# A change to a kernel

A Trainium2 kernel in raw Bass for eight cores. Each change is traced through the code before it is run; then its result is given, and at the end why.

## The inputs

From the reference program:

~~~python
kernel_name = 'mk_vit_tower_d1_tok_img768_r4_8f8e4e'
~~~

The reference program's inputs, by name, type and shape, before any split over the cores:

~~~text
x: float32 [64, 3, 224, 224]
L0_tok_W: float32 [192, 768]
L0_tok_b: float32 [192]
L0_attn_qkv_w: float32 [576, 192]
L0_attn_proj_w: float32 [192, 192]
L0_attn_proj_b: float32 [192]
L0_attn_rpe_w: float32 [16, 8]
L0_ffn_w_fc_sh: float32 [192, 192]
L0_ffn_w_proj_sh: float32 [192, 192]
L0_ffn_w1: float32 [8, 192, 192]
L0_ffn_w2: float32 [8, 192, 192]
L0_ffn_router_w: float32 [8, 192]
L0_ffn_balance_bias: float32 [8]
~~~

## The kernel

This version passes the check below. Parts that the changes do not touch are left out, as marked.

~~~python
import numpy as np
import concourse.bass as bass
from concourse import mybir
from concourse.alu_op_type import AluOpType as ALU
from contextlib import ExitStack
CORES = 8
IMAGES, CHANNELS, SIDE = 64, 3, 224
GRID = 14
PATCH = SIDE // GRID
TOKENS = GRID * GRID
C = 192
HEADS = 12
HD = C // HEADS
EXPERTS = 8
EPS = 1e-5
PAIRS = IMAGES // 2 // CORES
HALF = TOKENS // 2
TILES = 4
PT = 2 * TOKENS
# ... lines 20 to 25 left out
NEAR = 3
VD = C + HEADS * NEAR
HID = (EXPERTS + 1) * C
HT = (HID + 127) // 128
RT = EXPERTS * C // 128
SHARED = HT - RT
SHARED_ORDER = [*reversed(range(RT, HT))]
LAST_ROWS = HID - 128 * (HT - 1)
UNITS = 2 * HEADS // 2
OGROUPS = 2 * GROUPS
PROB_BUFS, HID_BUFS = 4, 8
# ... lines 37 to 46 stand in the diff
SLOTS = PAIRS * UNITS + Y_AT + 1
LN1_AT, XN_AT, XT_AT, PROJ_BIAS_AT = 2, 3, 5, 5
QK_AT, V_AT = (8, 10, 11), (9, 3)
QK_FIRST_AT, SELECTORS_AT, PATCHES_FROM = (0, 1), (1, 2), 3
EARLY_RESULTS = (6,)
PATCHES_AT = {PATCHES_FROM + TILES * (n - 2) + t: (n, t) for n in range(2, PAIRS) for t in range(TILES)}
H_RAW_AT = {PATCHES_FROM + TILES * (n - 2) + 2 * b + 1: (n, b) for n in range(2, PAIRS) for b in range(2)}
IDLE_FROM = (UNITS + min(SECOND_AT)) // UNITS
LOW_CHI, LOW_HD, LOW_EXPERT, LOW_HEAD = range(4)
def buckets():
    alpha, beta, gamma = 1.9, 3.8, 15.2
    at = np.stack(np.meshgrid(np.arange(GRID), np.arange(GRID), indexing="ij"), -1).reshape(-1, 2).astype(np.float64)
    far = np.round(np.sqrt(((at[:, None] - at[None]) ** 2).sum(-1)))
    log = np.minimum(np.round(alpha + np.log(np.maximum(far, 1e-09) / alpha) / np.log(gamma / alpha) * (beta - alpha)), beta)
    b = np.where(far <= alpha, np.round(far).astype(np.int64), log.astype(np.int64))
    return b - b.min()
def window(half, bucket):
    b = buckets()[half * HALF:(half + 1) * HALF]
    cols = np.nonzero((b == bucket).any(0))[0]
    return int(cols.min()), int(cols.max()) + 1
def unit(U):
    return U // UNITS, U % UNITS // (HEADS // 2), U % (HEADS // 2)
def planned(table, S):
    return [(f, n) for f in reversed(range(PAIRS)) for n in table.get(S - UNITS * (f + 1), ())]
def qk_due(S):
    if S in QK_FIRST_AT:
        return [(0, QK_FIRST_AT.index(S) + 1)]
    return [((S - at) // UNITS + 1, g) for g, at in enumerate(QK_AT)
            if (S - at) % UNITS == 0 and 1 <= (S - at) // UNITS + 1 < PAIRS]
def has_short_products(S):
    p, s = divmod(S, UNITS)
    chain = IDLE_FROM <= p <= PAIRS and s in (INV_T_AT, SPREAD_AT, SPREAD_AT + 1, PROJ_AT, X2T_AT, HIDDEN_AT, ROUTE_AT)
    coming = p >= IDLE_FROM and (qk_due(S) or p + 1 < PAIRS and s in (V_AT[0], XT_AT))
    return bool(chain or coming or IDLE_FROM <= p < PAIRS and s == V_AT[1])
# ... lines 81 to 87 stand in the diff
    return sum(not by_vector(g, n) for g in range(f + 1) for n in range(i if g == f else RT))
def hid_at(f, i):
    return (RT * f + i) % HID_BUFS
def vit_kernel(nc, a, out):
    f32 = mybir.dt.float32
    f32r = mybir.dt.float32r
    u32 = mybir.dt.uint32
    ACT = mybir.ActivationFunctionType
    AX = mybir.AxisListType
    ctx = ExitStack()
    with ctx:
        def sb(name, shape, dt=f32):
            return ctx.enter_context(nc.sbuf_tensor(name, shape, dt))
        def sem(name):
            return ctx.enter_context(nc.semaphore(name))
# ... lines 103 to 112 left out
        masks = sb("masks", [HALF, 2, NEAR, TOKENS], mybir.dt.uint8)
        ident = sb("ident", [128, 128])
        selectors = sb("selectors", [SLOT + 2 * HEADS, RT * 128], f32r)
# ... lines 116 to 132 left out
        probs_rows = sb("probs", [128, PROB_BUFS, 2, 2, TOKENS])
        neg_max = sb("neg_max", [HALF, PROB_BUFS, 2, 2])
        prob_sum = sb("prob_sum", [HALF, 2, TILES, HEADS])
        inv_sum = sb("inv_sum", [HALF, TILES, 2, HEADS])
        probs_t = sb("probs_t", [HALF, 2, 2 * TOKENS])
        probs_th = sb("probs_th", [HALF, 2, 2, 2 * TOKENS], f32r)
        probs_tl = sb("probs_tl", [HALF, 2, 2, 2 * TOKENS], f32r)
# ... lines 140 to 154 left out
        probs = probs_rows[0:HALF]
        y = x[:].rearrange("q t k c -> q (t k c)")[0:HALF, 0:TILES * C].rearrange("q (t c) -> q t c", t=TILES)
        diff = v_raw[:, :, C:VD]
        logits_t = high[:].bitcast(f32)[LAST_ROWS:LAST_ROWS + EXPERTS, :]
        comb_t, inv_t = gates_t[0:2 * EXPERTS, :], gates_t[SLOT:SLOT + 2 * HEADS, :]
        expert_sel = selectors[0:2 * EXPERTS, :].rearrange("q (j n) -> q j n", j=RT)
# ... lines 161 to 163 left out
        bank = [ctx.enter_context(nc.psum_tensor(f"bank{i}", [128, 512], f32)) for i in range(8)]
        SCORE, PROBT, OUT, FC, GATE, Y = (0, 1), 2, 3, 4, 5, (6, 7)
        TOK = (FC, GATE)
        w_tok_in, norm_w_in, attn_w_in, masks_raw_in, fc_w_in, late_w_in = (
            sem("w_tok_in"), sem("norm_w_in"), sem("attn_w_in"), sem("masks_raw_in"), sem("fc_w_in"), sem("late_w_in"))
        x_in = [sem(f"x_in_{t}") for t in range(TILES)]
        masks_ready, fc_high_ready, fc_low_ready, selectors_ready = (
            sem("masks_ready"), sem("fc_high_ready"), sem("fc_low_ready"), sem("selectors_ready"))
        warm_in, constants_set = sem("warm_in"), sem("constants_set")
        weights_split, bias_w_ready, bias_w_in = sem("weights_split"), sem("bias_w_ready"), sem("bias_w_in")
        tok_ready, h_raw_in, h_ready, h_pb_ready = sem("tok_ready"), sem("h_raw_in"), sem("h_ready"), sem("h_pb_ready")
        stats_ready, moments_ready, var_ready, rstd_ready, xn_written, xn_ready = (
            [sem(name + which) for which in ("_1", "_2")]
            for name in ("stats_ready", "moments_ready", "var_ready", "rstd_ready", "xn_written", "xn_ready"))
# ... lines 178 to 185 stand in the diff
        inv_half, inv_ready, invt_ready, inv_high_in, inv_in = (
            sem("inv_half"), sem("inv_ready"), sem("invt_ready"), sem("inv_high_in"), sem("inv_in"))
        inv_spread, o_normed = sem("inv_spread"), sem("o_normed")
        proj_ready, h2_ready = sem("proj_ready"), sem("h2_ready")
        x2t_ready, x2t_high_in, x2t_in, logits_in, logits_ready, exp_ready = (
            sem("x2t_ready"), sem("x2t_high_in"), sem("x2t_in"), sem("logits_in"), sem("logits_ready"), sem("exp_ready"))
        routing = sem("routing")
        comb_ready, combt_ready, comb_high_in, combt_in = (
            sem("comb_ready"), sem("combt_ready"), sem("comb_high_in"), sem("combt_in"))
        gated_ready = sem("gated_ready")
        shared_ready, shared_relu, shared_hid = sem("shared_ready"), sem("shared_relu"), sem("shared_hid")
        fc_ready, gate_ready, gate_in, r_ready, squared, hid_by_pool, hid_by_vector, hid_used = (
            sem("fc_ready"), sem("gate_ready"), sem("gate_in"), sem("r_ready"), sem("squared"), sem("hid_by_pool"),
            sem("hid_by_vector"), sem("hid_used"))
        y_ready, y_in, y_stored = sem("y_ready"), sem("y_in"), sem("y_stored")
        fc_raw = hid[:].rearrange("q j t -> q (j t)")[:, 0:2 * HT * 128].rearrange("q (c n) -> q c n", c=2)
        qk_raw = probs_rows[:].rearrange("q a b c t -> q (a b c t)")[:, 0:4 * GROUPS * 128].rearrange("q (c n) -> q c n", c=2)
        SELECTOR_COLS = RT * 128 // 2
        selectors_raw = [t[0:SLOT + 2 * HEADS].rearrange("q t c -> q (t c)")[:, 0:SELECTOR_COLS] for t in (h[:, PAIRS - 2], h[:, PAIRS - 1])]
        masks_raw = [o[0:HALF].rearrange("q g t -> q (g t)")[:, 2 * VD:2 * VD + NEAR * TOKENS],
                     probs_t[:].rearrange("q j t -> q (j t)")[:, 0:NEAR * TOKENS]]
# ... lines 207 to 214 left out
                      (k_far[:], a["k_far"]), (w_vd_in[:, :, 0:C], a["w_v"])]
        mask_loads = [(masks_raw[half], a["masks"][:, half]) for half in range(2)]
        late_loads = [(b_proj[:], a["b_proj"])]
        late_loads += [(selectors_raw[i], a["selectors"][:, i * SELECTOR_COLS:(i + 1) * SELECTOR_COLS]) for i in range(2)]
        late_loads += [(expert_no[:], a["expert_no"]), (w_proj[:], a["w_proj"]), (b_rt[:], a["b_rt"]), (w_out[:], a["w_out"])]
        def plain(ap):
            return ap.bitcast(f32)
# ... lines 222 to 234 stand in the diff
            return (GATE, OUT)[i % 2] if spread_out(f, i) else GATE
        def hidden_done(engine, n):
            f, i = divmod(n, RT)
            if by_vector(f, i):
                engine.wait_ge(hid_by_vector, n + 1 - relus(f, i + 1))
            else:
                engine.wait_ge(hid_by_pool, relus(f, i + 1))
        def hid_buffer_free(engine, f, i):
            g, before = divmod(RT * f + i - HID_BUFS, RT)
            if g >= 0 and before == RT - 1:
                engine.wait_ge(y_ready, 2 * g + 2)
            elif g >= 0:
                engine.wait_ge(hid_used, (RT - 1) * g + before + 1)
# ... lines 248 to 276 left out
        def _(pool):
# ... lines 278 to 282 left out
            for half in range(2):
                pool.tensor_copy(masks[:, half].rearrange("q m t -> q (m t)"), masks_raw[half]).then_inc(masks_ready, 1)
# ... lines 285 to 287 left out
            def token_bias(q, b):
                pool.wait_ge(h_raw_in, 2 * (q - 1) + b + 1)
                pool.wait_ge(norm_w_in, 16 * len(norm_loads))
                tiles = h[:, q, 2 * b:2 * b + 2, :]
                pool.tensor_tensor(tiles, tiles, b_tok[:].to_broadcast([HALF, 2, C]), ALU.add).then_inc(h_ready, 1)
# ... lines 293 to 296 left out
            def v_low(q, b):
                pool.wait_ge(v_high_in, 2 * q + b + 1)
                for e in range(4):
                    at = v[:, 2 * b:2 * b + 2, e::4, :]
                    last = pool.tensor_tensor(
                        at[:, :, :, e * SLOT + HD:(e + 1) * SLOT],
                        v_raw[:, 2 * b:2 * b + 2, 0:C].rearrange("q t (g e d) -> q t g e d", e=4, d=HD)[:, :, :, e, :],
                        plain(at[:, :, :, e * SLOT:e * SLOT + HD]), ALU.subtract)
# ... lines 305 to 318 left out
            def gated_square(f, i):
                if by_vector(f, i):
                    return
                tile = hid[:, hid_at(f, i), :]
                pool.wait_ge(r_ready, relus(f, i + 1))
                pool.tensor_tensor(tile, tile, tile, ALU.mult).then_inc(squared, 1)
                pool.wait_ge(gate_in, RT * f + i + 1)
                pool.wait_ge(squared, relus(f, i + 1))
                pool.tensor_tensor(tile, tile, gate[:, i % 2, :], ALU.mult).then_inc(hid_by_pool, 1)
# ... lines 328 to 334 left out
                    pool.wait_ge(probs_high_ready, U + 1)
                pool.tensor_tensor(probs_tl[:, U % 2, jt, :], probs_t[:, jt, :],
                                   plain(probs_th[:, U % 2, jt, :]), ALU.subtract).then_inc(probs_low_ready, 1)
            inverse_std(0, 0)
            token_bias(1, 0)
            v_low(0, 0)
            token_bias(1, 1)
# ... lines 342 to 356 stand in the diff
                    selectors_rounded(SELECTORS_AT.index(S))
                if S in H_RAW_AT:
                    token_bias(*H_RAW_AT[S])
                if q < PAIRS and s == LN1_AT:
                    inverse_std(0, q)
                if p < PAIRS and s == V_AT[1]:
                    v_low(p, 1)
# ... lines 364 to 373 left out
        def _(act):
            def fc_high(j):
                cols = slice(j * 128, (j + 1) * 128)
                act.wait_ge(fc_w_in, 16)
                nc.scalar.copy(w_fc[:, 0, :, cols], fc_raw[:, :, cols]).then_inc(fc_high_ready, 1)
            def h_raw(q, b):
# ... lines 380 to 382 left out
                nc.scalar.copy(h[:, q, 2 * b:2 * b + 2, :],
                               bank[TOK[b]][0:HALF, 0:2 * C].rearrange("q (t c) -> q t c", t=2)).then_inc(h_raw_in, 1)
            def xt_out(q):
                for c in range(2):
                    act.wait_ge(xt_ready, 2 * q + c + 1)
                    nc.scalar.copy(xt[:, 0, :] if c == 0 else high[:], bank[xt_banks(q)[c]][:, 0:PT]).then_inc(xt_high_in, 1)
            def qk_high(q, g):
                act.wait_ge(qk_ready, 2 * GROUPS * q + 2 * g + 1)
                nc.scalar.copy(q_high[:, g, :], bank[qk_banks(q, g)[0]][:, 0:PT]).then_inc(qk_high_in, 1)
                act.wait_ge(qk_ready, 2 * GROUPS * q + 2 * g + 2)
                nc.scalar.activation(k[:, 0, g, :], bank[qk_banks(q, g)[1]][:, 0:PT], ACT.Identity,
                                     bias=k_far[:, 0:1]).then_inc(qk_high_in, 1)
            def v_out(q, b):
                act.wait_ge(v_ready, 2 * q + b + 1)
                before = UNITS * (q - 1) + UNITS // 2 * (b + 1)
                if q:
                    act.wait_ge(max_ready, 2 * before)
                    act.wait_ge(pv_done, before)
                source = bank[v_bank(q, b)][0:HALF, 0:2 * VD].rearrange("q (t c) -> q t c", t=2)
                nc.scalar.copy(v_raw[:, 2 * b:2 * b + 2, :], source).then_inc(v_raw_in, 1)
                for e in range(4):
# ... lines 404 to 422 stand in the diff
            def probst_out(U, jt):
                act.wait_ge(probst_ready, 2 * U + jt + 1)
                if jt == 0:
                    if U >= 2:
                        act.wait_ge(pv_done, U - 1)
                    nc.scalar.copy(probs_th[:, U % 2, jt, :], bank[PROBT][0:HALF, 0:PT])
                if U >= 1:
                    act.wait_ge(probs_low_ready, 2 * (U - 1) + jt + 1)
                nc.scalar.copy(probs_t[:, jt, :], bank[PROBT][0:HALF, 0:PT]).then_inc(probst_in, 1)
            def o_out(U):
                pair, img, hp = unit(U)
                act.wait_ge(pv_done, U + 1)
                if pair:
                    act.wait_ge(proj_ready, 2 * pair)
                nc.scalar.copy(o[:, hp // 2, img * TOKENS:(img + 1) * TOKENS], bank[OUT][:, 0:TOKENS]).then_inc(o_in, 1)
            def shared_out(f):
                for n in range(SHARED):
                    rows = rows_of(SHARED_ORDER[n])
                    act.wait_ge(shared_ready, SHARED * f + n + 1)
                    if n == 0:
                        nc.scalar.copy(logits_t, bank[chain_banks(f)[0]][LAST_ROWS:LAST_ROWS + EXPERTS, 0:PT]).then_inc(logits_in, 1)
                    nc.scalar.activation(hid[0:rows, HID_BUFS + n, :], bank[chain_banks(f)[n]][0:rows, 0:PT],
                                         ACT.Relu).then_inc(shared_relu, 1)
            def tile_out(f, i):
                if not by_vector(f, i):
                    act.wait_ge(fc_ready, RT * f + i + 1)
                    hid_buffer_free(act, f, i)
                    nc.scalar.activation(hid[:, hid_at(f, i), :], bank[fc_bank(f, i)][:, 0:PT], ACT.Relu).then_inc(r_ready, 1)
                act.wait_ge(gate_ready, RT * f + i + 1)
                if RT * f + i >= 2:
                    hidden_done(act, RT * f + i - 2)
                nc.scalar.copy(gate[:, i % 2, :], bank[gate_bank(f, i)][:, 0:PT]).then_inc(gate_in, 1)
            act.wait_ge(attn_w_in, 16 * len(attn_loads))
            h_raw(1, 0)
            xt_out(0)
# ... lines 458 to 464 stand in the diff
                chain = 0 <= f < PAIRS
                def outputs():
# ... lines 467 to 483 stand in the diff
                                         bank[coming_banks(p)[1]][0:HALF, PT:PT + TILES * EXPERTS], ACT.Exp, scale=-1.0).then_inc(exp_ready, 1)
                for pair, g in qk_due(S):
                    qk_high(pair, g)
                if chain and s == INV_T_AT:
                    act.wait_ge(invt_ready, f + 1)
                    nc.scalar.copy(high[0:2 * HEADS, :], bank[chain_banks(f)[0]][0:2 * HEADS, 0:PT]).then_inc(inv_high_in, 1)
                if p < PAIRS and s == V_AT[1]:
                    v_out(p, 1)
                if q < PAIRS and s == V_AT[0]:
                    v_out(q, 0)
                if q < PAIRS and s == XT_AT:
                    xt_out(q)
                if chain and s == X2T_AT:
                    for c in range(2):
                        act.wait_ge(x2t_ready, 2 * f + c + 1)
# ... lines 499 to 510 stand in the diff
                    fc_high(S)
                if s == PROJ_AT:
                    outputs()
                if chain and s == GATES_AT:
                    act.wait_ge(combt_ready, f + 1)
                    nc.scalar.copy(high[0:2 * EXPERTS, :], bank[GATE][0:2 * EXPERTS, 0:PT]).then_inc(comb_high_in, 1)
        @block.vector
        def _(dve):
            def value_weights():
                for c in range(2):
                    dve.wait_ge(bias_w_ready, c + 1)
                    nc.vector.tensor_copy(w_vd_in[:, c, C:VD], bank[Y[c]][:, 0:HEADS * NEAR]).then_inc(bias_w_in, 1)
# ... lines 523 to 538 left out
            def normalise_end(which, n, src):
# ... lines 540 to 542 left out
                elif n:
# ... lines 544 to 567 left out
            def qk_low(q, g):
                n = 2 * GROUPS * q + 2 * g
                dve.wait_ge(qk_high_in, n + 1)
                stack(queries[:, g, :], q_high[:, g, :], bank[qk_banks(q, g)[0]][:, 0:PT], LOW_HD).then_inc(qk_in, 1)
                dve.wait_ge(qk_high_in, n + 2)
                dve.wait_ge(qk_in, n + 1)
                nc.vector.scalar_tensor_tensor(out=k[:, 1, g, :], in0=bank[qk_banks(q, g)[1]][:, 0:PT], scalar=k_far[:, 0:1],
# ... lines 575 to 583 stand in the diff
                    for half in range(2):
                        lo, hi = window(half, m)
# ... lines 586 to 598 stand in the diff
                dve.wait_ge(o_in, OGROUPS * f + GROUPS + g + 1)
                nc.vector.tensor_tensor(o[:, g, :], bank[chain_banks(f)[g % 2]][:, 0:PT], o[:, g, :], ALU.mult).then_inc(o_normed, 1)
            def h2_from(f):
                for b in range(2):
                    dve.wait_ge(proj_ready, 2 * f + b + 1)
                    dve.wait_ge(h_pb_ready, f + 1)
                    rows = h[:, f, 2 * b:2 * b + 2, :]
# ... lines 606 to 612 left out
            def route(f):
# ... lines 614 to 638 left out
                then(nc.vector.tensor_reduce(weight_sum[:, 0], kept[:, 1], AX.X, ALU.add))
# ... lines 640 to 642 left out
                for copy in range(2):
                    nc.vector.tensor_tensor(comb[:, :, copy, :], kept[:, 1],
                                            weight_sum[:, 2].unsqueeze(2).to_broadcast([HALF, TILES, EXPERTS]),
                                            ALU.mult).then_inc(comb_ready, 1)
            def gated_square(f, i):
                value, tile = bank[fc_bank(f, i)][:, 0:PT], hid[:, hid_at(f, i), :]
                dve.wait_ge(fc_ready, RT * f + i + 1)
                dve.wait_ge(gate_in, RT * f + i + 1)
                hid_buffer_free(dve, f, i)
                nc.vector.scalar_tensor_tensor(out=tile, in0=value, scalar=0.0, in1=gate[:, i % 2, :],
                                               op0=ALU.max, op1=ALU.mult).then_inc(gated_ready, 1)
                dve.wait_ge(gated_ready, RT * f + i + 1 - relus(f, i + 1))
                nc.vector.tensor_tensor(tile, value, tile, ALU.mult).then_inc(hid_by_vector, 1)
            def y_out(f):
                for b in range(2):
# ... lines 658 to 660 left out
                    nc.vector.tensor_tensor(y[:, 2 * b:2 * b + 2, :],
                                            bank[Y[b]][0:HALF, 0:2 * C].rearrange("q (t c) -> q t c", t=2),
# ... lines 663 to 682 left out
            value_weights()
            xt_stacks(0)
            qk_low(0, 0)
            dve.wait_ge(masks_ready, 2)
            for S in range(SLOTS):
                p, s = divmod(S, UNITS)
                f, q = p - 1, p + 1
# ... lines 690 to 695 stand in the diff
                    for pair, g in qk_due(S):
                        qk_low(pair, g)
                    if chain and s == INV_T_AT:
                        dve.wait_ge(inv_high_in, f + 1)
                        stack(inv_t, high[0:2 * HEADS, :], bank[chain_banks(f)[0]][0:2 * HEADS, 0:PT], LOW_HEAD,
                              2 * HEADS).then_inc(inv_in, 1)
                    if chain and s == SPREAD_AT:
                        o_norm(f, 0)
                        o_norm(f, 1)
                    if chain and s == SPREAD_AT + 1:
                        o_norm(f, 2)
                    if q < PAIRS and s == XT_AT:
                        xt_stacks(q)
                    if chain and s == X2T_AT:
                        x2t_stacks(f)
                if S in QK_FIRST_AT or s in EARLY_RESULTS:
# ... lines 712 to 718 stand in the diff
                        gated_square(*tile)
                if S not in QK_FIRST_AT and s not in EARLY_RESULTS:
                    short_results()
                if chain and s == GATES_AT:
                    dve.wait_ge(comb_high_in, f + 1)
                    stack(comb_t, high[0:2 * EXPERTS, :], bank[GATE][0:2 * EXPERTS, 0:PT], LOW_EXPERT,
                          2 * EXPERTS).then_inc(combt_in, 1)
                if chain and s == INV_AT:
                    dve.wait_ge(probs_ready, 2 * UNITS * (f + 1))
                    nc.vector.reciprocal(inv_sum[:, :, 0, :], prob_sum[:, f % 2]).then_inc(inv_half, 1)
                    dve.wait_ge(inv_half, f + 1)
                    nc.vector.tensor_copy(inv_sum[:, :, 1, :], inv_sum[:, :, 0, :]).then_inc(inv_ready, 1)
# ... lines 731 to 748 left out
        def _(pe):
            def bias_weights():
                pe.wait_ge(weights_split, 3)
                for c in range(2):
                    for kt, kn in ((0, CLO), (1, CHI)):
                        last = nc.tensor.matmul(bank[Y[c]][:, 0:HEADS * NEAR], w_qo[0:kn, kt, c * 128:(c + 1) * 128],
# ... lines 755 to 769 left out
            def patch_products(q, t):
# ... lines 771 to 773 left out
                elif t % 2 == 0 and q:
# ... lines 775 to 778 left out
                                            x[:, t, kt, :], w_tok[:, kt, :], start=kt == 0, stop=kt == KX - 1)
                last.then_inc(tok_ready, 1)
            def x_transposed(q):
                pe.wait_ge(xn_ready[0], q + 1)
                if 1 <= q <= IDLE_FROM:
                    pe.wait_ge(v_high_in, 2 * q)
                transposes(xt_banks(q), xt_ready)
# ... lines 786 to 792 stand in the diff
                    cols = slice((i * GROUPS + g) * 128, (i * GROUPS + g + 1) * 128)
                    if i and q > 1 and g == 0:
                        pe.wait_ge(exp_ready, q - 1)
                    channels(bank[qk_banks(q, g)[i]][:, 0:PT], lambda part, c: w_qk[:, part, c, cols],
                             lambda n: xt[:, n, :], False).then_inc(qk_ready, 1)
            def v_products(q, b):
                at = bank[v_bank(q, b)]
                if 1 <= q < IDLE_FROM + 1 - b:
                    pe.wait_ge(qk_in, 2 * GROUPS * q + (2 * GROUPS if b else 2))
                for t in (2 * b, 2 * b + 1):
                    last = channels(at[0:HALF, (t % 2) * VD:(t % 2 + 1) * VD], lambda part, c: w_vd[:, part, c],
                                    lambda n: xt[:, n, t * HALF:(t + 1) * HALF], True)
                last.then_inc(v_ready, 1)
# ... lines 806 to 812 stand in the diff
                high_rows = slice(slot * SLOT, slot * SLOT + HD)
                both = slice(slot * SLOT, (slot + 1) * SLOT)
                keys = slice(img * TOKENS, (img + 1) * TOKENS)
                for half in range(2):
                    at = bank[SCORE[e]][0:HALF, half * TOKENS:(half + 1) * TOKENS]
                    rows = slice(img * TOKENS + half * HALF, img * TOKENS + (half + 1) * HALF)
                    nc.tensor.matmul(at, queries[both, g, rows], k[both, 0, g, keys], start=True, stop=False)
                    last = nc.tensor.matmul(at, queries[high_rows, g, rows], k[high_rows, 1, g, keys], start=False, stop=True)
                last.then_inc(scores_ready, 1)
            def probs_transposed(U, jt):
                if jt == 0:
                    pe.wait_ge(probs_ready, 2 * U + 2)
                if U or jt:
                    pe.wait_ge(probst_in, 2 * U + jt)
                else:
                    pe.wait_ge(qk_in, 4)
                for e in range(2):
                    for half in range(2):
                        first = e * TOKENS + half * HALF
                        last = nc.tensor.transpose(bank[PROBT][0:HALF, first:first + HALF],
                                                   probs[:, U % PROB_BUFS, e, half, jt * HALF:(jt + 1) * HALF],
                                                   ident[0:HALF, 0:HALF])
                last.then_inc(probst_ready, 1)
            def values(U):
                pair, img, hp = unit(U)
                pe.wait_ge(probs_low_ready, 2 * U + 2)
                if hp == 0:
                    pe.wait_ge(v_in, 2 * pair + img + 1)
# ... lines 841 to 843 left out
                for i, (e, jt, part) in enumerate(terms):
                    last = nc.tensor.matmul(bank[OUT][:, 0:TOKENS], v[:, 2 * img + jt, 2 * hp + e, :],
                                            part[:, U % 2, jt, e * TOKENS:(e + 1) * TOKENS],
# ... lines 847 to 872 left out
            def first_product(f, at, j, rows):
                return channels(at, lambda part, c: w_fc[:, part, c, j * 128:j * 128 + rows], lambda n: x2t[:, f % 2, n, :], False)
# ... lines 875 to 881 left out
            def logits_transposed(f):
                pe.wait_ge(logits_in, f + 1)
                if f + 1 < IDLE_FROM:
# ... lines 885 to 887 left out
                                            logits_t[:, t * HALF:(t + 1) * HALF],
                                            ident[LAST_ROWS:LAST_ROWS + EXPERTS, LAST_ROWS:LAST_ROWS + EXPERTS],
                                            start=True, stop=True)
                last.then_inc(logits_ready, 1)
            def gates_transposed(f):
                pe.wait_ge(comb_ready, 3 * f + 3)
                if f:
# ... lines 895 to 900 stand in the diff
                last.then_inc(combt_ready, 1)
            def tile_products(f, i):
                if spread_out(f, i) and not spread_out(f, i - 1):
                    pe.wait_ge(o_in, ALL_UNITS // 2)
                    pe.wait_ge(probst_in, 2 * ALL_UNITS)
                before = RT * f + i - (2 if spread_out(f, i - 1) else 1)
                if before >= 0 and by_vector(*divmod(before, RT)):
                    hidden_done(pe, before)
                elif before >= 0:
                    pe.wait_ge(r_ready, relus(before // RT, before % RT + 1))
                first_product(f, bank[fc_bank(f, i)][:, 0:PT], i, 128).then_inc(fc_ready, 1)
                if i == 0:
                    pe.wait_ge(combt_in, f + 1)
                if before >= 0:
                    pe.wait_ge(gate_in, before + 1)
                nc.tensor.matmul(bank[gate_bank(f, i)][:, 0:PT], expert_sel[:, i, :], comb_t, start=True,
                                 stop=True).then_inc(gate_ready, 1)
            def second_product(f, n):
# ... lines 919 to 924 left out
                else:
                    hidden_done(pe, RT * f + j)
                for b in range(2):
                    if n == 0:
                        if f:
                            pe.wait_ge(y_in, 2 * (f - 1) + b + 1)
                        else:
                            pe.wait_ge(qk_in, 2 * GROUPS * (IDLE_FROM + 1))
                        nc.tensor.matmul(bank[Y[b]][0:HALF, 0:2 * C], nothing[:, 0:HALF], nothing, start=True, stop=False)
                    for t in (2 * b, 2 * b + 1):
                        last = nc.tensor.matmul(bank[Y[b]][0:HALF, (t % 2) * C:(t % 2 + 1) * C],
                                                tile[:, t * HALF:(t + 1) * HALF], w_out[0:rows, j, :],
                                                start=False, stop=n == HT - 1 and t % 2 == 1)
                    if n == HT - 1:
# ... lines 939 to 945 stand in the diff
                    return
                for pair, g in qk_due(S):
                    pe.wait_ge(qk_in, 2 * GROUPS * pair + 2 * g + 2)
                if s == INV_T_AT:
                    pe.wait_ge(inv_in, f + 1)
                if s == SPREAD_AT:
                    pe.wait_ge(o_normed, GROUPS * f + 2)
                if s == SPREAD_AT + 1:
                    pe.wait_ge(o_normed, GROUPS * f + 3)
                if p < PAIRS and s == V_AT[1]:
                    pe.wait_ge(v_high_in, 2 * p + 2)
                if s == PROJ_AT:
                    pe.wait_ge(h2_ready, 2 * f + 2)
                if q < PAIRS and s == XT_AT:
                    pe.wait_ge(xt_in, 2 * q + 2)
                if s == X2T_AT:
                    pe.wait_ge(x2t_in, 2 * f + 2)
                if s == HIDDEN_AT:
                    pe.wait_ge(shared_relu, SHARED * f + 2)
                if s == ROUTE_AT:
                    pe.wait_ge(exp_ready, f + 1)
                if q < PAIRS and s == V_AT[0]:
                    pe.wait_ge(v_high_in, 2 * q + 1)
            def short_products(S):
                p, s = divmod(S, UNITS)
# ... lines 971 to 977 stand in the diff
                    if pair:
                        qk_products(pair, g)
                if chain and s == INV_T_AT:
                    inverse_transposed(f)
                if chain and s == SPREAD_AT:
                    spread(f, 0)
                    spread(f, 1)
# ... lines 985 to 1013 left out
            qk_products(0, 0)
            patch_products(1, 3)
            pe.wait_ge(bias_w_in, 3)
            pe.wait_ge(constants_set, 3)
            v_products(0, 0)
            scores(0, 0)
            scores(0, 1)
# ... lines 1021 to 1047 stand in the diff
                    gates_transposed(p - 1)
def lay_out(i):
    f = np.float32
    def two(w):
        return np.ascontiguousarray(np.stack([w[:CLO], np.concatenate([w[CLO:], w[CLO:]])], 1))
    r = {}
    x = i["x"].reshape(CORES * PAIRS, 2, CHANNELS, GRID, PATCH, GRID, PATCH).transpose(0, 2, 4, 6, 1, 3, 5)
# ... lines 1055 to 1084 left out
    b = buckets().reshape(2, HALF, TOKENS)
    r["masks"] = np.ascontiguousarray(np.stack([b == m for m in range(NEAR)], 2).transpose(1, 0, 2, 3).reshape(HALF, 2, -1).astype(f))
    r["ident"] = np.eye(128, dtype=f)
    twice = lambda n: np.tile(np.arange(n), 2)[:, None]
    r["selectors"] = np.zeros((SLOT + 2 * HEADS, RT * 128), f)
    r["selectors"][:2 * EXPERTS] = twice(EXPERTS) == np.arange(RT * 128) // C
# ... lines 1091 to 1096 left out
def kernel(**inputs):
# ... lines 1098 to 1108 left out
    return np.concatenate([got.results[c]["out"].reshape(IMAGES // CORES, TOKENS, C) for c in range(CORES)])
~~~

## The check

Each version is built for the chip and then run in the instruction-level simulator with its race detector on. The run must end, and the outputs must be finite and agree with the reference within bounds. A version can fail by a data race, a semaphore race, a deadlock, NaN or inf, wrong values, a read of memory that it has not written, or a refusal by the build. The simulator fills memory that was never written with NaN and refuses most reads of bytes that still belong to an earlier tile.

## Change 1, to the kernel above

~~~diff
--- before.py
+++ after.py
@@ -37,10 +37,10 @@
 WARMERS = 3
 VECTOR_TILES, LAST_VECTOR_TILES = (0, 6, 10), (0, 2, 4, 6, 8, 9, 11)
 ALL_UNITS = PAIRS * UNITS
-PROBT_LAG, VALUE_LAG = 2, 3
+PROBT_LAG, VALUE_LAG = 1, 2
 INV_AT, INV_T_AT, SPREAD_AT, PROJ_AT, XN2_AT, X2T_AT, HIDDEN_AT, ROUTE_AT, GATES_AT = 0, 1, 2, 4, 5, 6, 7, 8, 9
-TILES_FROM, SECOND_LAG, TWO_TILES = GATES_AT + 1, 2, 4
-TILES_AT = {TILES_FROM + n: tuple(i for i in range(RT) if i - (i >= TWO_TILES) == n) for n in range(RT - 1)}
+TILES_FROM, SECOND_LAG = GATES_AT + 1, 2
+TILES_AT = {TILES_FROM + i: (i,) for i in range(RT)}
 SECOND_AT = {S + SECOND_LAG: tuple(SHARED + i for i in tiles) for S, tiles in TILES_AT.items()}
 SECOND_AT[TILES_FROM + SECOND_LAG] = (0, 1, 2)
 Y_AT = max(SECOND_AT) + 1
@@ -81,7 +81,7 @@
 def spread_out(f, i):
     if i < 0:
         f, i = f - 1, RT - 1
-    return UNITS * (f + 1) + TILES_FROM + i - (i >= TWO_TILES) > ALL_UNITS + VALUE_LAG
+    return UNITS * (f + 1) + TILES_FROM + i > ALL_UNITS + VALUE_LAG
 def by_vector(f, i):
     return i in (LAST_VECTOR_TILES if f == PAIRS - 1 else VECTOR_TILES)
 def relus(f, i):
@@ -178,8 +178,8 @@
         xt_ready, xt_high_in, xt_in = sem("xt_ready"), sem("xt_high_in"), sem("xt_in")
         qk_ready, qk_high_in, qk_in = sem("qk_ready"), sem("qk_high_in"), sem("qk_in")
         v_ready, v_raw_in, v_high_in, v_in = sem("v_ready"), sem("v_raw_in"), sem("v_high_in"), sem("v_in")
-        scores_ready, scores_in, biased, max_ready, probs_ready = (
-            sem("scores_ready"), sem("scores_in"), sem("biased"), sem("max_ready"), sem("probs_ready"))
+        scores_ready, biased, max_ready, probs_ready = (
+            sem("scores_ready"), sem("biased"), sem("max_ready"), sem("probs_ready"))
         probst_ready, probst_in, probs_high_ready, probs_low_ready = (
             sem("probst_ready"), sem("probst_in"), sem("probs_high_ready"), sem("probs_low_ready"))
         pv_done, o_in = sem("pv_done"), sem("o_in")
@@ -222,13 +222,13 @@
         def qk_banks(q, g):
             return (SCORE, (PROBT, OUT), (FC, GATE))[g] if q == 0 else coming_banks(q - 1)
         def coming_banks(p):
-            return Y if p < IDLE_FROM else SCORE
+            return Y if p < IDLE_FROM else (FC, GATE) if p < PAIRS else SCORE
         def v_bank(q, b):
             return Y[0] if q == 0 and b == 0 else coming_banks(q - 1 + b)[1]
         def xt_banks(q):
             return coming_banks(q - 1) if q else SCORE
         def chain_banks(f):
-            return (FC, GATE) if f + 1 < IDLE_FROM else SCORE
+            return (FC, GATE) if f + 1 < PAIRS else SCORE
         def fc_bank(f, i):
             return (FC, PROBT)[i % 2] if spread_out(f, i) else FC
         def gate_bank(f, i):
@@ -342,15 +342,12 @@
             for S in range(SLOTS):
                 p, s = divmod(S, UNITS)
                 f, q = p - 1, p + 1
-                now = planned(TILES_AT, S)
                 if 0 <= S - PROBT_LAG < ALL_UNITS:
                     low_probs(S - PROBT_LAG, 0)
-                for tile in now[:1]:
+                for tile in planned(TILES_AT, S):
                     gated_square(*tile)
                 if 0 <= S - PROBT_LAG < ALL_UNITS:
                     low_probs(S - PROBT_LAG, 1)
-                for tile in now[1:]:
-                    gated_square(*tile)
                 if S < HT:
                     fc_low(S)
                 if S in SELECTORS_AT:
@@ -404,19 +401,14 @@
                     last = nc.scalar.copy(v[:, 2 * b:2 * b + 2, e::4, e * SLOT:e * SLOT + HD],
                                           source[:, :, 0:C].rearrange("q t (g e d) -> q t g e d", e=4, d=HD)[:, :, :, e, :])
                 last.then_inc(v_high_in, 1)
-            def scores_out(U):
-                for e in range(2):
-                    act.wait_ge(scores_ready, 2 * U + e + 1)
-                    if e == 0 and U >= PROB_BUFS:
-                        act.wait_ge(probst_ready, 2 * (U - PROB_BUFS + 1))
-                    nc.scalar.copy(probs[:, U % PROB_BUFS, e].rearrange("q i t -> q (i t)"),
-                                   bank[SCORE[e]][0:HALF, 0:PT]).then_inc(scores_in, 1)
             def exponentials(U, e):
                 pair, img, hp = unit(U)
                 act.wait_ge(max_ready, 2 * U + e + 1)
+                if e == 0 and U >= PROB_BUFS:
+                    act.wait_ge(probst_ready, 2 * (U - PROB_BUFS + 1))
                 for half in range(2):
                     last = nc.scalar.activation(
-                        probs[:, U % PROB_BUFS, e, half, :], probs[:, U % PROB_BUFS, e, half, :], ACT.Exp,
+                        probs[:, U % PROB_BUFS, e, half, :], bank[SCORE[e]][0:HALF, half * TOKENS:(half + 1) * TOKENS], ACT.Exp,
                         bias=neg_max[:, U % PROB_BUFS, e, half:half + 1],
                         accum_out=prob_sum[:, pair % 2, 2 * img + half, 2 * hp + e:2 * hp + e + 1])
                 last.then_inc(probs_ready, 1)
@@ -458,7 +450,6 @@
             qk_high(0, 0)
             v_out(0, 0)
             h_raw(1, 1)
-            scores_out(0)
             for S in range(SLOTS):
                 p, s = divmod(S, UNITS)
                 f, q = p - 1, p + 1
@@ -467,17 +458,16 @@
                     U = S - VALUE_LAG - 1
                     if 0 <= U < ALL_UNITS and U % 2 == 1:
                         o_out(U)
-                if S + 1 < ALL_UNITS:
-                    scores_out(S + 1)
+                if S < ALL_UNITS:
+                    exponentials(S, 0)
                 if 0 <= S - PROBT_LAG < ALL_UNITS:
                     probst_out(S - PROBT_LAG, 0)
-                if 0 <= S - 1 < ALL_UNITS:
-                    exponentials(S - 1, 0)
-                tiles = planned(TILES_AT, S)
-                for tile in tiles[:1]:
+                for tile in planned(TILES_AT, S):
                     tile_out(*tile)
                 if s != PROJ_AT:
                     outputs()
+                if S < ALL_UNITS:
+                    exponentials(S, 1)
                 if chain and s == ROUTE_AT:
                     act.wait_ge(logits_ready, f + 1)
                     nc.scalar.activation(sig[:, 0].rearrange("q t e -> q (t e)"),
@@ -499,12 +489,8 @@
                         nc.scalar.copy(x2t[:, f % 2, 0, :] if c == 0 else high[:], bank[chain_banks(f)[c]][:, 0:PT]).then_inc(x2t_high_in, 1)
                 if chain and s == HIDDEN_AT:
                     shared_out(f)
-                if 0 <= S - 1 < ALL_UNITS:
-                    exponentials(S - 1, 1)
                 if 0 <= S - PROBT_LAG < ALL_UNITS:
                     probst_out(S - PROBT_LAG, 1)
-                for tile in tiles[1:]:
-                    tile_out(*tile)
                 if S in H_RAW_AT:
                     h_raw(*H_RAW_AT[S])
                 if S < HT:
@@ -575,9 +561,8 @@
                                                in1=plain(k[:, 0, g, :]), op0=ALU.add, op1=ALU.subtract).then_inc(qk_in, 1)
             def bias(U, e):
                 pair, img, hp = unit(U)
-                sc = probs[:, U % PROB_BUFS, e]
                 done = 2 * U + e
-                dve.wait_ge(scores_in, done + 1)
+                dve.wait_ge(scores_ready, done + 1)
                 if hp == 0 and e == 0:
                     dve.wait_ge(v_raw_in, 2 * pair + img + 1)
                 for i, m in enumerate((2, 1, 0)):
@@ -586,13 +571,17 @@
                         if i:
                             dve.wait_ge(biased, 6 * done + 2 * i + half - 1)
                         at = (2 * hp + e) * NEAR + m
+                        sc = bank[SCORE[e]][0:HALF, half * TOKENS + lo:half * TOKENS + hi]
                         nc.vector.scalar_tensor_tensor(
-                            out=sc[:, half, lo:hi], in0=masks[:, half, m, lo:hi],
-                            scalar=diff[:, 2 * img + half, at:at + 1], in1=sc[:, half, lo:hi],
+                            out=sc, in0=masks[:, half, m, lo:hi],
+                            scalar=diff[:, 2 * img + half, at:at + 1], in1=sc,
                             op0=ALU.mult, op1=ALU.add).then_inc(biased, 1)
             def row_max(U, e):
                 dve.wait_ge(biased, 12 * U + 6 * e + 6)
-                nc.vector.tensor_reduce(neg_max[:, U % PROB_BUFS, e, :], probs[:, U % PROB_BUFS, e], AX.X, ALU.max,
+                if U >= PROB_BUFS:
+                    dve.wait_ge(probs_ready, 2 * (U - PROB_BUFS) + e + 1)
+                nc.vector.tensor_reduce(neg_max[:, U % PROB_BUFS, e, :],
+                                        bank[SCORE[e]][0:HALF, 0:PT].rearrange("q (i t) -> q i t", i=2), AX.X, ALU.max,
                                         negate=True).then_inc(max_ready, 1)
             def o_norm(f, g):
                 dve.wait_ge(inv_spread, GROUPS * f + g + 1)
@@ -690,6 +679,7 @@
                 chain = 0 <= f < PAIRS
                 if S < ALL_UNITS:
                     bias(S, 0)
+                    row_max(S, 0)
                 if s == Y_AT % UNITS and 0 <= p - 1 - Y_AT // UNITS < PAIRS:
                     y_out(p - 1 - Y_AT // UNITS)
                 def short_results():
@@ -712,7 +702,6 @@
                     short_results()
                 if S < ALL_UNITS:
                     bias(S, 1)
-                    row_max(S, 0)
                     row_max(S, 1)
                 for tile in planned(TILES_AT, S):
                     if by_vector(*tile):
@@ -786,7 +775,7 @@
             def qk_products(q, g):
                 if 1 <= q <= IDLE_FROM and g == 0:
                     pe.wait_ge(xt_in, 2 * q + 2)
-                elif 1 <= q <= IDLE_FROM:
+                elif q:
                     pe.wait_ge(v_high_in, 2 * q + 1)
                     pe.wait_ge(qk_in, 2 * GROUPS * q + 2 * g)
                 for i in range(2):
@@ -806,7 +795,7 @@
             def scores(U, e):
                 pair, img, hp = unit(U)
                 if U:
-                    pe.wait_ge(scores_in, 2 * U + e - 1)
+                    pe.wait_ge(probs_ready, 2 * U + e - 1)
                 g, slot = divmod(2 * hp + e, 4)
                 if img == 0:
                     pe.wait_ge(qk_in, 2 * GROUPS * pair + 2 * g + 2)
@@ -895,6 +884,8 @@
                     pe.wait_ge(gate_in, RT * f)
                 else:
                     pe.wait_ge(shared_relu, SHARED)
+                if IDLE_FROM <= f + 1 and f + 2 < PAIRS:
+                    pe.wait_ge(v_high_in, 2 * (f + 2) + 1)
                 for t in range(TILES):
                     last = nc.tensor.transpose(bank[GATE][0:2 * EXPERTS, t * HALF:(t + 1) * HALF],
                                                comb[:, t].rearrange("q a e -> q (a e)"), ident[0:HALF, 0:HALF])
@@ -939,7 +930,14 @@
                         last.then_inc(y_ready, 1)
                     elif b == 1 and not shared:
                         last.then_inc(hid_used, 1)
-            def scores_banks_free(S):
+            def tile_taken(f, i):
+                n = RT * f + i
+                if by_vector(f, i):
+                    hidden_done(pe, n)
+                else:
+                    pe.wait_ge(r_ready, relus(f, i + 1))
+                pe.wait_ge(gate_in, n + 1)
+            def short_results_taken(S):
                 p, s = divmod(S, UNITS)
                 f, q = p - 1, p + 1
                 if not has_short_products(S):
@@ -971,7 +969,12 @@
                 f, q = p - 1, p + 1
                 chain = 0 <= f < PAIRS
                 if has_short_products(S):
-                    pe.wait_ge(scores_in, 2 * min(S + 2, ALL_UNITS))
+                    if p == PAIRS:
+                        pe.wait_ge(probs_ready, 2 * ALL_UNITS)
+                        short_results_taken(S - 1)
+                    else:
+                        for tile in planned(TILES_AT, S):
+                            tile_taken(*tile)
                 if chain and s == ROUTE_AT:
                     logits_transposed(f)
                 for pair, g in qk_due(S):
@@ -1021,27 +1024,26 @@
             qk_products(0, 1)
             for S in range(SLOTS):
                 p, s = divmod(S, UNITS)
-                scores_banks_free(S - 1)
                 if S + 1 < ALL_UNITS:
                     scores(S + 1, 0)
-                    scores(S + 1, 1)
                 if S == 0:
                     pe.wait_ge(h_raw_in, 2)
                     qk_products(0, GROUPS - 1)
                 if 0 <= S - PROBT_LAG < ALL_UNITS:
                     probs_transposed(S - PROBT_LAG, 0)
-                tiles = planned(TILES_AT, S)
-                for tile in tiles[:1]:
+                if p < PAIRS:
+                    short_results_taken(S - 1)
+                for tile in planned(TILES_AT, S):
                     tile_products(*tile)
                 if S in PATCHES_AT:
                     patch_products(*PATCHES_AT[S])
+                if S + 1 < ALL_UNITS:
+                    scores(S + 1, 1)
+                if 0 <= S - PROBT_LAG < ALL_UNITS:
+                    probs_transposed(S - PROBT_LAG, 1)
                 short_products(S)
                 for tile in planned(SECOND_AT, S):
                     second_product(*tile)
-                if 0 <= S - PROBT_LAG < ALL_UNITS:
-                    probs_transposed(S - PROBT_LAG, 1)
-                for tile in tiles[1:]:
-                    tile_products(*tile)
                 if 0 <= S - VALUE_LAG < ALL_UNITS:
                     values(S - VALUE_LAG)
                 if 0 <= p - 1 < PAIRS and s == GATES_AT:
~~~

### Trace

1. The hunks, in order.
- Constants: lags go from 2, 3 to 1, 2. TILES_AT goes to one tile per slot, 10..21. SECOND_AT then spans 12..23 and Y_AT is 24.
- `spread_out`: the TWO_TILES term goes.
- Semaphores: `scores_in` goes.
- Banks: `coming_banks` becomes Y, (FC, GATE) or SCORE. `chain_banks` is (FC, GATE) for f+1 < PAIRS.
- Pool: one loop over the planned tiles.
- Scalar functions: `scores_out` goes. `exponentials` reads PSUM banks SCORE[e] and writes `probs`.
- Scalar prologue: `scores_out(0)` goes.
- Scalar loop: `exponentials(S, 0)` comes first and `exponentials(S, 1)` after `outputs`. Both are now for unit S instead of S - 1.
- Vector `bias` and `row_max`: in place on the SCORE banks.
- Vector loop: `row_max(S, 0)` moves up behind `bias(S, 0)`.
- Tensor functions: waits in `qk_products`, `scores`, `gates_transposed` and `short_products`, with new `tile_taken`, and `scores_banks_free` renamed `short_results_taken`.
- Tensor loop: reordered around `scores(S + 1, 1)` and `short_products`.

2. Schedule by hand. PAIRS = 4, UNITS = 12, ALL_UNITS = 48, RT = 12, HT = 14, SHARED = 2. Tiles of f run at S = 12(f+1)+10+i: f=0 at 22..33, f=1 at 34..45, f=2 at 46..57, f=3 at 58..69. No slot has two tiles, so dropping the `[1:]` loops loses none. Second products of f=0 run at 24..35. `y_out(0)` falls at S=36, where `s == 0` and p-1-2 = 0. SLOTS = 48+24+1 = 73, so `y_out(3)` at S=72 is included. IDLE_FROM = 24//12 = 2, unchanged.

3. Operand legality. `bias` has out and in1 in PSUM as fp32 and in0 in SBUF (uint8 masks). That is one PSUM tensor input, which the Trainium skill's PSUM page allows, and a 4-byte write. `row_max` has one PSUM input. `exponentials` reads PSUM fp32 and writes SBUF. All start at partition 0. These operands close as legal.

4. First trips, score banks. `scores(0, 0)` and `scores(0, 1)` stand before the tensor loop and raise `scores_ready` to 2. `img == 0` makes each wait for `qk_in` ≥ 2, which the vector prologue's `qk_low(0, 0)` supplies, so the old contents of SCORE have been read. `bias(0, 0)` waits for `scores_ready` ≥ 1. Its six passes are chained per half by `biased`. `row_max(0, 0)` waits for `biased` ≥ 6 and raises `max_ready` to 1. `exponentials(0, 0)` waits for exactly 1, reads bank 0 and raises `probs_ready` to 1. `scores(1, 0)` waits for `probs_ready` ≥ 2+0-1 = 1. Bank 0 is handed tensor → vector → scalar → tensor without a gap.

5. Scalar at S=0, after `exponentials(0, 0)`. `S - PROBT_LAG` = -1, so no `probst_out`. No tile is planned. `outputs()` has U = -3, so no `o_out`. Then comes `exponentials(0, 1)`, whose first line is `act.wait_ge(max_ready, 2 * U + e + 1)`: it needs `max_ready` ≥ 2. Question: can the vector engine give the second increment without anything that the scalar queue holds behind this wait?

6. Vector at S=0. The order is `bias(0, 0)`, `row_max(0, 0)` (`max_ready` = 1), no `y_out`, then `if S in QK_FIRST_AT or s in EARLY_RESULTS:` `short_results()`. QK_FIRST_AT = (0, 1) is unchanged, so S=0 takes this branch. Only afterwards come `bias(0, 1)` and `row_max(0, 1)`, the latter making `max_ready` 2.

`qk_due(0)` returns [(0, 1)], so `short_results` calls `qk_low(0, 1)`. There n = 2, and `dve.wait_ge(qk_high_in, n + 1)` needs `qk_high_in` ≥ 3.

7. Who raises `qk_high_in` to 3? Only `qk_high` increments it. The scalar prologue is `h_raw(1, 0)`, `xt_out(0)`, `qk_high(0, 0)`, `v_out(0, 0)`, `h_raw(1, 1)`. It calls `qk_high` once, leaving the value at 2. The next call is in the loop: `for pair, g in qk_due(S):` `qk_high(pair, g)`, and it stands below `exponentials(S, 1)` and the ROUTE_AT block.

So scalar waits for `max_ready` ≥ 2 before `qk_high(0, 1)`, while vector waits for `qk_high_in` ≥ 3 before `row_max(0, 1)`. Scalar and vector queues are strict FIFO by the Trainium skill's TensorE page, and a wait holds the issuing engine's later instructions. Neither can pass the other.

8. Did the kernel before avoid this? There scalar at S=0 ran `scores_out(1)`, and `exponentials(S - 1, 1)` was guarded out at S=0 and stood below `qk_high`. The vector's early results therefore met their `qk_high`. Moving the exponentials to unit S and above the short copies is what closes the cycle.

9. Is there another route? The tensor engine at S=0 issues `scores(1, 0)`, waits for `h_raw_in` ≥ 2 and runs `qk_products(0, 2)`. It then stops at `scores(1, 1)`, which wants `probs_ready` ≥ 2, owed by `exponentials(0, 1)`. Pool raises neither semaphore in any printed line. No third party breaks the cycle.

10. The same pattern at `EARLY_RESULTS = (6,)`: at S=18, f=0, the vector's `x2t_stacks(0)` runs before `row_max(18, 1)`. The scalar's x2t copies, the ones incrementing `x2t_high_in`, stand below `exponentials(18, 1)`. The body of `x2t_stacks` is left out, so its wait is not seen, but this slot would come only after the stop at S=0.

11. Remaining places, briefly. `tile_taken` in `short_products` waits for the same slot's vector tile. At s=6 the tile is i=8, which is not in (0, 6, 10) for f<3, so no extra cycle arises there. For f=3 it falls at S=66, where p=5 has no short products. `neg_max` reuse is held by the new `probs_ready` wait from U=4. The new `probs` reuse wait in `exponentials` is for `probst_ready` ≥ 2(U-3), reached from U-4's transposes in slot U-3.

12. Could a race be reported before the stop? In the first slot bank 0 is ordered as in step 4. Bank 1 is written by `scores(0, 1)` and read by nobody until `bias(0, 1)`, which is never reached. `qk_products(0, 2)` writes FC and GATE after the wait for `h_raw_in` ≥ 2, which covers the scalar's two copies out of TOK. Nothing printed shows an unordered pair before the stop.

13. Weighing: the cycle between `exponentials(0, 1)` and `qk_low(0, 1)` is met in the first slot on every schedule and depends on no unseen line. The forecast is that the run halts with scalar waiting for `max_ready` ≥ 2 and vector waiting for `qk_high_in` ≥ 3.

Verdict before the run: it deadlocks (chance of passing: 3 in 100).

### Result

The version deadlocked.

~~~text
DeadlockException: Deadlock detected!
simulate(): machine quiescent with 30 timeline(s) still parked — deadlock:
  core 0 I-133: parked on SemWait { wait: SyncWait { sync_type: semaphore, id: 111, ant_name: Some("fc_high_ready"), wait_mode: sem_ge_imm, wait_value: Some(1), wait_reg: None }, receive_overhead_ns: 35 }
  core 0 I-2058: parked on SemWait { wait: SyncWait { sync_type: semaphore, id: 139, ant_name: Some("qk_high_in"), wait_mode: sem_ge_imm, wait_value: Some(3), wait_reg: None }, receive_overhead_ns: 7 }
  core 0 I-4109: parked on SemWait { wait: SyncWait { sync_type: semaphore, id: 148, ant_name: Some("probs_ready"), wait_mode: sem_ge_imm, wait_value: Some(2), wait_reg: None }, receive_overhead_ns: 12 }
[cut]
~~~

## Trying a fix

Steps 5 to 7 and step 9 found this: `qk_high_in` at 3 parks vector in `qk_low(0, 1)`, and `probs_ready` at 2 parks tensor in `scores(1, 1)`. The cut message omits scalar. Step 10's slot also blocks tensor, so vector's results move last. Likewise `elif q:` makes `qk_products(3, 0)` at S=32 await `v_high_in` 7, due at S=33.

~~~diff
--- before.py
+++ after.py
@@ -699,6 +699,4 @@
                     if chain and s == X2T_AT:
                         x2t_stacks(f)
-                if S in QK_FIRST_AT or s in EARLY_RESULTS:
-                    short_results()
                 if S < ALL_UNITS:
                     bias(S, 1)
@@ -707,6 +705,5 @@
                     if by_vector(*tile):
                         gated_square(*tile)
-                if S not in QK_FIRST_AT and s not in EARLY_RESULTS:
-                    short_results()
+                short_results()
                 if chain and s == GATES_AT:
                     dve.wait_ge(comb_high_in, f + 1)
@@ -776,5 +773,5 @@
                 if 1 <= q <= IDLE_FROM and g == 0:
                     pe.wait_ge(xt_in, 2 * q + 2)
-                elif q:
+                elif 1 <= q <= IDLE_FROM:
                     pe.wait_ge(v_high_in, 2 * q + 1)
                     pe.wait_ge(qk_in, 2 * GROUPS * q + 2 * g)
~~~

Vector now raises `max_ready` to 2 before it needs `qk_high(0, 1)`, and the x2t slots follow the same order. For pair 3, `tile_taken` and `short_results_taken` still guard FC and GATE, so the restored condition loses no needed wait. The remaining risk is another bank or buffer handover in the reordered slots, above all inside left-out functions whose waits relied on the longer lags. The printed handovers recount cleanly, which weighs towards a pass. Chance of passing: 72 in 100.

The patched version passed the check.

The pass confirms that `short_results()` after `row_max(S, 1)`, with the old `elif` bound back, leaves no stop or reported race; it was not run on a chip. This cures both waits. No run tested the `elif` or the `s == 6` order alone, and the latter rests on the left-out `x2t_stacks`. Given up are vector's early results; by the printed waits, moving scalar's `qk_high` above `exponentials(S, 1)` in slots 0 and 1 would serve there.

## Why change 1 failed

The deciding rule is that scalar and vector run their queues in strict FIFO, as the Trainium skill's TensorE page says. Before the change, scalar's exponentials lagged a unit and `exponentials(S - 1, 1)` stood below `qk_high`, so vector's early results found their input. For the later wait the rule is the same on one queue: tensor cannot wait for a count owed to its own later product. A chip would hang too, since the waits alone form the cycle; not run.

The trace in hindsight. Step 7 decided it, and step 9 held in adding the tensor engine. Step 11's list of remaining places is incomplete: it passes over the change in `qk_products` from `elif 1 <= q <= IDLE_FROM:` to `elif q:`. By the printed slot tables the version would stop there in slot 32 even with the earlier slots repaired.

Step 10's second cycle rests on the left-out body of `x2t_stacks`. The stop in slot 0 left it unreached, and no run met it. The patched version does not have it: vector's short results now follow `row_max(S, 1)` in every slot.

Left unnamed by the trace was slot 1, where `qk_low(0, 2)` and `exponentials(1, 1)` would form the same cycle; the moved `short_results()` covers it. The deadlock does not settle step 11.

To carry over. When a wait moves earlier on one in-order queue, list every increment now behind it and check whether the engine that owes the wait must first consume one of them. Do this for the slots where a branch changes that engine's order, here `QK_FIRST_AT` and `EARLY_RESULTS`. When a wait's condition widens, check for each new case that its count is not owed to a later instruction on the same queue.
